# A change to a kernel

A Trainium2 kernel in raw Bass. Each change is traced through the code before it is run; then its result is given, and at the end why.

## The inputs

From the reference program:

~~~python
kernel_name = 'mk_conv_seq_d2_conv_nchw512_367a32'
~~~

The reference program's inputs, by name, type and shape:

~~~text
x: float32 [8, 512, 32, 32]
L0_conv_gn1_scale: float32 [512]
L0_conv_gn1_bias: float32 [512]
L0_conv_w_qkv: float32 [1536, 512]
L0_conv_b_qkv: float32 [1536]
L0_conv_w_proj: float32 [512, 512]
L0_conv_b_proj: float32 [512]
L0_conv_gn2_scale: float32 [512]
L0_conv_gn2_bias: float32 [512]
L1_conv_v_qkv: float32 [1536, 512]
L1_conv_g_qkv: float32 [1536]
L1_conv_v_out: float32 [512, 512]
L1_conv_g_out: float32 [512]
~~~

## The kernel

This version passes the check below. Parts that the changes do not touch are left out, as marked.

~~~python
import concourse.bass as bass
from concourse import mybir
from contextlib import ExitStack
B, C, N = 8, 512, 1024
HEADS = 8
CH = C // HEADS
P = 128
KB = C // P
NT = N // P
HALF = 512
PAIRS = HEADS // 2
UNITS0 = HEADS * 2
UNITS = UNITS0 + 2
STEPS0 = 4 * UNITS0
GN_EPS = 1e-5
RMS_EPS = 1e-4
RES = 2.0 ** -0.5
f32 = mybir.dt.float32
f32r = mybir.dt.float32r
# ... lines 20 to 44 stand in the diff
    ctx = ExitStack()
    with ctx:
# ... lines 47 to 50 left out
        def sem(name):
            return ctx.enter_context(nc.semaphore(name))
        d_wv = nc.dram_tensor("d_wv", [P, 4096], f32)
        d_wp = nc.dram_tensor("d_wp", [P, 4096], f32)
        d_qk = nc.dram_tensor("d_qk", [PAIRS, P, 2048], f32)
# ... lines 56 to 58 left out
        X = sb("X", [P, KB, N])
        XA = sb("XA", [P, KB, N])
        HH = sb("HH", [P, KB, N], f32r)
        HL = sb("HL", [P, KB, N], f32r)
        VT = sb("VT", [P, NT, N], f32r)
        ST = sb("ST", [P, 10, N], f32r)
        PB = sb("PB", [P, 8, N])
        PT = sb("PT", [P, 4, 2, HALF], f32r)
        W = [sb("W0", [P, 4096], f32r), sb("W1", [P, 4096], f32r)]
# ... lines 68 to 70 left out
        ones = sb("ones", [P, P])
# ... lines 72 to 74 left out
        mv = small[:, 48:56].rearrange("p (k s) -> p k s", k=KB)
        gmean, dev, wvar = small[:, 56:60], small[:, 60:64], small[:, 64:68]
        veps, rstd, coefA = small[:, 68:72], small[:, 72:76], small[:, 76:80]
        coefT, coefB = small[:, 80:84], small[:, 84:88]
# ... lines 79 to 83 left out
        bq, bk, bv = vec[:, 0:4], vec[:, 4:8], vec[:, 8:12]
        gs1, gb1, gs2, gb2, bp = (vec[:, 12 + 4 * i:16 + 4 * i] for i in range(5))
        g_l1 = vec[:, 32:48]
# ... lines 87 to 97 stand in the diff
            return ST[:, 6 + 2 * kind + part, :]
        w_full = [w[:, :].rearrange("p (h k n) -> p h k n", h=2, k=KB) for w in W]
        def w_qk(pair):
            w = W[1 if pair < 2 else 0][:, 2048 * (pair % 2):2048 * (pair % 2) + 2048]
            return w.rearrange("p (h k n) -> p h k n", h=2, k=KB)
# ... lines 103 to 118 left out
        s_dve_step = sem("dve_step")
        s_expo_set = sem("s_expo_set")
        s_const_set = sem("const_set")
        s_x_next = sem("x_next")
# ... lines 123 to 128 left out
        s_stack_a = sem("stack_a")
        s_stack_b = sem("stack_b")
        s_out_done = sem("out_done")
        s_big_full = sem("big_full")
        s_big_hi = sem("big_hi")
        s_v_ready = sem("v_ready")
        s_nat_ready = sem("nat_ready")
# ... lines 136 to 140 left out
        s_exp_done = sem("exp_done")
# ... lines 142 to 144 left out
        s_a_done = sem("a_done")
        s_a_hi = sem("a_hi")
        s_a_lo = sem("a_lo")
        s_a_lo_last = sem("s_a_lo_last")
        s_pr_ready = sem("pr_ready")
        s_gn_mean = sem("gn_mean")
# ... lines 151 to 161 stand in the diff
        s_r_ready = sem("r_ready")
        s_y_ready = sem("y_ready")
# ... lines 164 to 170 left out
        ld_qk = [sem(f"ld_qk{i}") for i in range(PAIRS)]
# ... lines 172 to 181 left out
        def product_parts(i):
            k = i % KB
            if i // KB == 0:
                return [(slice(0, HALF), 1.0)]
# ... lines 186 to 193 stand in the diff
            eng.sem_inc(s_waited, 1)
        def src_x(b):
            return x[b].rearrange("(k p) n -> p k n", p=P)
        @block.sync
        def _(sp):
# ... lines 199 to 213 left out
            for i in range(2):
                sp.dma_start(XA[:, i, :], wqk_t[2 + i]).then_inc(s_in_l0, 16)
            sp.wait_ge(s_split_lo, 6)
            sp.dma_start(d_wv[:], W[0][:].bitcast(f32)).then_inc(s_stored_l0, 16)
            sp.dma_start(d_wp[:], W[1][:].bitcast(f32)).then_inc(s_stored_l0, 16)
# ... lines 219 to 221 left out
            sp.dma_start(XA[:], src_x(0)).then_inc(s_x_next, 16)
            for i, dst in enumerate((d_u, d_m, d_g)):
                sp.wait_ge(s_prod_lo, KB * (i + 1))
                sp.dma_start(dst[:], product_stage(i).bitcast(f32)).then_inc(s_stored_l1, 16)
# ... lines 226 to 235 stand in the diff
                    own_wait(sp)
                moves = [("q", 64 * head, 0, 0), ("q", 64 - 64 * head, 0, 1)]
                moves += [("kh", q, 1, 0) for q in (0, 64)] + [("kl", q, 1, 1) for q in (0, 64)]
                for kind, to, what, part in moves:
                    sp.dma_start(stack(kind, head)[to:to + 64, :].bitcast(f32),
                                 unstacked(what, part)[rows, :].bitcast(f32))\
                      .then_inc(s_stack, 16)
# ... lines 243 to 256 stand in the diff
                stack_head(b, 1, 0)
                sp.dma_start(W[1][:].bitcast(f32), d_wp[:]).then_inc(s_ld_wp, 16)
# ... lines 259 to 262 left out
                sp.dma_start(W[0][:].bitcast(f32), d_g[:]).then_inc(s_ld_g, 16)
                stack_head(b, 3, 1)
                sp.wait_ge(s_big_full, big_count(b, ("proj", KB - 1)))
# ... lines 266 to 279 stand in the diff
                for j in range(8):
                    sp.wait_ge(s_y_out, b * 8 + j + 1 + CREDIT)
                    own_wait(sp)
                    c, e = j // 4, j % 4
                    sp.dma_start(out[b].rearrange("(k p) n -> p k n", p=P)[:, e, HALF * c:HALF * c + HALF],
                                 X[:, e, HALF * c:HALF * c + HALF]).then_inc(s_out_done, 16)
# ... lines 286 to 288 left out
        def _(pe):
            mm = nc.tensor.matmul
            def split_product(dst, stat, mov, ks):
                n, i = 3 * len(ks), 0
                for k in ks:
                    for sp_, mp_ in ((0, 0), (0, 1), (1, 0)):
                        last = mm(dst, stat(sp_, k), mov(mp_, k), start=(i == 0), stop=(i == n - 1))
                        i += 1
                return last
            def group_means(n, tile, operand, ready):
                pe.wait_ge(ready, n)
                mm(tile[:, 0:KB], gavg[:], operand, start=True, stop=True).then_inc(s_big_full, 1)
# ... lines 301 to 317 left out
            for i in range(KB):
# ... lines 319 to 322 left out
                last.then_inc(s_big_full, 1)
            pe.wait_ge(s_in_vec, 48)
            pe.wait_ge(s_prod_lo, SETUP_BIG - 1)
            group_means(1, big[0], mv[:, :, 0], s_gn_mean)
            pe.wait_ge(s_prod_lo, SETUP_BIG)
            group_means(1, big[1], wvar, s_gn_var)
# ... lines 329 to 338 stand in the diff
                        pe.wait_ge(reader, b * per + k + (2 if kind in ("gna", "gnb") else 1))
                    else:
                        pe.wait_ge(s_gn_veps, 2 * b + 1)
# ... lines 342 to 361 stand in the diff
                        pe.wait_ge(s_p_norm, b * 72 + 4 * u + 4)
                    if n >= 2:
                        pe.wait_ge(s_pt_ready, b * 144 + n - 1)
                    for t in range(4):
                        last = nc.tensor.transpose(tps[n % 2][:, P * t:P * t + P],
                                                   PB[:, 4 * (u % 2) + t, P * s:P * s + P], ident[:])
                    last.then_inc(s_t_full, 1)
                def values0(n):
# ... lines 370 to 376 stand in the diff
                        else:
                            pe.wait_ge(s_a_done, b * 16 + u - 1)
                    pe.wait_ge(s_pt_ready, b * 144 + n + 1)
                    for part in range(2):
# ... lines 381 to 384 left out
                def scores0(u, tb):
                    head = u // 2 % 2
                    if tb == 0 and u % 2 == 0:
                        pe.wait_ge((s_stack_a, s_stack_b)[head], (b * PAIRS + u // 4 + 1) * 96)
                    t = released(("s", 4 * u + tb))
                    tok = P * (4 * (u % 2) + tb)
                    for half in range(2):
                        cols = slice(HALF * half, HALF * half + HALF)
                        for i, kind in enumerate(("kh", "kl")):
                            last = mm(t[:, cols], stack("q", head)[:, tok:tok + P], stack(kind, head)[:, cols],
# ... lines 395 to 413 stand in the diff
                    if n > 0:
                        values0(n - 2)
                        values0(n - 1)
# ... lines 417 to 426 stand in the diff
                                last = mm(t[:, cols], w_full[1][:, wp, k, P * o:P * o + P], (HH, HL)[ap][:, k, cols],
                                          start=(k == 0 and i == 0), stop=(k == PAIRS - 1 and i == 2))
                    return last
# ... lines 430 to 437 stand in the diff
                    project_out(released(("proj", o)), o, range(PAIRS)).then_inc(s_big_full, 1)
                group_means(2 * b + 2, released(("gna", 0)), mv[:, :, 0], s_gn_mean)
                group_means(2 * b + 2, released(("gnb", 0)), wvar, s_gn_var)
# ... lines 441 to 446 stand in the diff
                    last.then_inc(s_big_full, 1)
                def project_vp(s):
                    t = released(("u", s))
                    split_product(t[:, 0:HALF], lambda h, k: (HH, HL)[h][:, k, P * s:P * s + P],
# ... lines 451 to 467 stand in the diff
                pe.wait_ge(s_ld_u, b * 16 + 16)
                for s in range(3):
                    project_vp(s)
                t = released(("r", 0))
                pe.wait_ge(s_diag_ready, b + 1)
                for half in range(2):
                    cols = slice(HALF * half, HALF * half + HALF)
                    last = mm(t[:, cols], ones[:], PB[:, 0, cols], start=True, stop=True)
                last.then_inc(s_big_full, 1)
                for s in range(3, NT):
                    project_vp(s)
                def scores1(i):
                    t = released(("s1", i))
                    for half in range(2):
                        cols = slice(HALF * half, HALF * half + HALF)
# ... lines 483 to 505 left out
                for c in range(2):
# ... lines 507 to 525 stand in the diff
            each_batch(pe, body)
        @block.scalar
        def _(act):
            act_fn = nc.scalar.activation
# ... lines 530 to 542 left out
            def product_hi(i):
# ... lines 544 to 546 left out
                for cols, factor in product_parts(i):
                    at = HALF * (i % KB)
# ... lines 549 to 556 left out
            act.wait_ge(s_q_scaled, PAIRS)
# ... lines 558 to 562 left out
            def norm_hi(n):
                for k in range(KB):
                    act.wait_ge(s_hn_f, n * 4 + k + 1)
                    act_fn(HH[:, k, :], XA[:, k, :], ACT.Copy).then_inc(s_hn_hi, 1)
# ... lines 567 to 586 stand in the diff
                    act.wait_ge(s_row_max, b * 64 + 4 * u + tb + 1)
                    i = 4 * (u % 2) + tb
                    act_fn(PB[:, i, :], t[:], ACT.Exp, bias=negmax[:, i:i + 1], accum_out=rowsum[:, i:i + 1])\
                        .then_inc(s_exp_done, 1)
                def pt_hi(u, s):
                    n = 8 * u + s
                    act.wait_ge(s_t_full, b * 144 + n + 1)
                    act_fn(pt_slot(u, s)[:, 0, :], tps[n % 2][:], ACT.Copy).then_inc(s_pt_hi, 1)
                def corr(u):
                    act.wait_ge(s_o_full, b * 24 + u + 1 + CREDIT)
                    if u:
# ... lines 598 to 616 stand in the diff
                    if tb == 2 and u >= 2:
# ... lines 618 to 638 stand in the diff
                    act_fn(ST[:, k, :], t[:], ACT.Copy).then_inc(s_big_hi, 1)
                act.wait_ge(s_diag_ready, b + 1)
                for s in range(NT):
                    t = full(("u", s))
                    act_fn(VT[:, s, 0:HALF], t[:, 0:HALF], ACT.Copy, scale=rcol[:, s:s + 1])\
                        .then_inc(s_big_hi, 1)
                def exps1(i):
                    act.wait_ge(s_neg_ready, b * 8 + i + 1)
                    act_fn(PB[:, i, :], PB[:, i, :], ACT.Exp, bias=negmax[:, i:i + 1], scale=rcol[:, i:i + 1],
                           accum_out=rowsum[:, i:i + 1]).then_inc(s_exp_done, 1)
                for i in range(4):
                    exps1(i)
                for c in range(2):
                    for tb in range(4):
                        pt_hi(UNITS0 + c, 2 * tb)
# ... lines 654 to 661 stand in the diff
            nc.gpsimd.memset(expo[:, 0:8], 0.5)
# ... lines 663 to 671 left out
            def group_rstd(n):
                pool.wait_ge(s_gn_veps, n)
                nc.gpsimd.tensor_tensor(rstd, veps, expo[:, 8:12], ALU.pow).then_inc(s_gn_rstd, 1)
            group_rstd(1)
            def body(b, last_batch):
                def normalise(n):
                    i = n % 8
                    pool.wait_ge(s_recip_done, b * 72 + n + 1)
# ... lines 680 to 712 stand in the diff
            V = nc.vector
            links = [0, 0]
            def link(instruction):
                instruction.then_inc(s_dve_step, 1)
                links[1] += 1
                dve.wait_ge(s_dve_step, links[0] + links[1])
            dve.sem_inc(s_y_out, CREDIT)
            dve.wait_ge(s_in_vec, 48)
            for n, rows in ((1, range(8, 12)), (2, range(0, 8))):
                dve.wait_ge(s_norm_pow, n)
                cols = slice(rows.start, rows.stop)
# ... lines 724 to 728 left out
            def product_lo(i):
                dve.wait_ge(s_prod_hi, i + 1)
                for cols, factor in product_parts(i):
                    at = HALF * (i % KB)
# ... lines 733 to 752 left out
            for i in range(PAIRS):
                dve.wait_ge(s_split_hi, i + 3)
                V.tensor_tensor(VT[:, 2 * i + 1, :], XA[:, (2, 3, 0, 1)[i], :], VT[:, 2 * i, :].bitcast(f32),
                                ALU.subtract).then_inc(s_split_lo, 1)
            for i in range(KB, 2 * KB):
                product_lo(i)
            def channel_stats(k):
                V.bn_stats(stats[:, k, 0:6], XA[:, k, 0:HALF])
                link(V.bn_stats(stats[:, k, 6:12], XA[:, k, HALF:N]))
                own_wait(dve)
                return V.bn_aggr(mv[:, k, :], stats[:, k, :])
            def group_var(tile, full_at):
                dve.wait_ge(s_big_full, full_at)
                link(V.tensor_copy(gmean, tile[:, 0:KB]))
# ... lines 767 to 785 stand in the diff
                     .then_inc(s_hn_ready, 1)
            dve.wait_ge(s_x_next, 16)
            for k in range(KB):
                last = channel_stats(k)
            last.then_inc(s_gn_mean, 1)
            for i in range(2 * KB, SETUP_BIG):
# ... lines 792 to 815 stand in the diff
                    dve.wait_ge(s_big_full, at(("s", 4 * u + tb)))
                    V.tensor_reduce(negmax[:, i:i + 1], tile(("s", 4 * u + tb))[:], axis=AX.X, op=ALU.max,
                                    negate=True).then_inc(s_row_max, 1)
                def recip(u, tb):
                    i = 4 * (u % 2) + tb
                    dve.wait_ge(s_exp_done, b * 72 + 4 * u + tb + 1)
                    V.reciprocal(rinv[:, i:i + 1], rowsum[:, i:i + 1]).then_inc(s_recip_done, 1)
                def pt_lo(u, s):
                    n = 8 * u + s
                    dve.wait_ge(s_pt_hi, b * 144 + n + 1)
                    V.tensor_tensor(pt_slot(u, s)[:, 1, :], tps[n % 2][:], pt_slot(u, s)[:, 0, :].bitcast(f32),
                                    ALU.subtract).then_inc(s_pt_ready, 1)
                def head_out(u):
                    dve.wait_ge(s_corr_done, b * 16 + u + 1)
                    r = slice(64 * (u // 2 % 2), 64 * (u // 2 % 2) + 64)
                    pair, c = u // 4, u % 2
# ... lines 832 to 880 stand in the diff
                     .then_inc(s_y_ready, 1)
                def vp_lo(s):
                    dve.wait_ge(s_big_hi, hi_count(b, ("u", s)))
# ... lines 884 to 888 left out
                dve.wait_ge(s_big_full, at(("sum", 0)))
# ... lines 890 to 910 left out
                    V.tensor_tensor_reduce(out=PB[:, i, :], in0=tile(("s1", i))[:], in1=RB[:], scale=1.0,
                                           scalar=NEG, op0=ALU.mult, op1=ALU.max,
                                           accum_out=rowmax1[:, i:i + 1]).then_inc(s_s1_ready, 1)
                def recip1(i):
                    dve.wait_ge(s_exp_done, b * 72 + 64 + i + 1)
                    V.reciprocal(rinv[:, i:i + 1], rowsum[:, i:i + 1]).then_inc(s_recip_done, 1)
                def layer_out(j):
                    c, e = j // 4, j % 4
                    dve.wait_ge(s_o_full, b * 24 + UNITS0 + j + 1 + CREDIT)
                    xs = X[:, e, HALF * c:HALF * c + HALF]
                    V.scalar_tensor_tensor(xs, ops[j % 2][:], wscale[:, 12 + e:13 + e], xs, ALU.mult, ALU.add)\
                     .then_inc(s_y_out, 1)
                for i in range(4):
# ... lines 924 to 964 stand in the diff
def kernel(**inputs):
# ... lines 966 to 998 left out
~~~

## The check

Each version is built for the chip and then run in the instruction-level simulator with its race detector on. The run must end, and the outputs must be finite and agree with the reference within bounds. A version can fail by a data race, a semaphore race, a deadlock, NaN or inf, wrong values, a read of memory that it has not written, or a refusal by the build. The simulator fills memory that was never written with NaN and refuses most reads of bytes that still belong to an earlier tile.

## Change 1, to the kernel above

~~~diff
--- before.py
+++ after.py
@@ -20,25 +20,33 @@
 ACT = mybir.ActivationFunctionType
 ALU = mybir.AluOpType
 AX = mybir.AxisListType
-BIG = [("v", 0), ("v", 1), ("qk", 0), ("qk", 1), ("v", 2), ("v", 3), ("v", 4)]
+QK_STEPS = (5, 7, 9, 11)
+def qk_part(step):
+    if step % 16 in QK_STEPS and step < STEPS0 - 16:
+        return 4 * (step // 16 + 1) + QK_STEPS.index(step % 16)
+    return None
+def a_parts(step):
+    return [divmod(i, 2) for i, at in enumerate(A_STEPS) if at == step]
+A_STEPS = (47, 49, 51, 53, 57, 60)
+BIG = [("v", 0)] + [("qk", j) for j in range(4)] + [("v", 1), ("v", 2), ("v", 3)]
 for _step in range(STEPS0):
-    if _step % 16 in (4, 8) and _step < STEPS0 - 16:
-        BIG.append(("qk", 2 * (_step // 16 + 1) + (_step % 16 - 4) // 4))
+    if qk_part(_step) is not None:
+        BIG.append(("qk", qk_part(_step)))
     BIG.append(("s", _step))
-    if _step < 3:
-        BIG.append(("v", 5 + _step))
 BIG += [("proj", k) for k in range(KB)] + [("gna", 0), ("gnb", 0)] + [("g", k) for k in range(KB)]
 BIG += [("y", 0), ("y", 1), ("sum", 0), ("y", 2), ("y", 3), ("u", 0), ("u", 1), ("u", 2), ("r", 0)]
-BIG += [("u", s) for s in range(3, NT)] + [("s1", t) for t in range(8)] + [("gna", 1), ("gnb", 1)]
+BIG += [("u", s) for s in range(3, NT)] + [("s1", t) for t in range(5)]
+BIG += [("gna", 1), ("s1", 5), ("gnb", 1), ("s1", 6), ("s1", 7)]
 NBIG = len(BIG)
 assert NBIG % 2 == 0
 HI = [key for key in BIG if key[0] in ("v", "qk", "y", "u")]
-BIG_AT = {name: i for i, name in enumerate(BIG)}
+BIG_LAST = [key for key in BIG if key not in (("gna", 1), ("gnb", 1))]
 SETUP_BIG = 3 * KB
 BIG_BASE = SETUP_BIG + 2
-DVE_LINKS = 23
+DVE_LINKS = 24
 SCALE0 = float(CH) ** -0.5
 SCALE1 = float(C) ** -0.5
+XC_PARTS = [(0, slice(0, HALF)), (0, slice(HALF, N))] + [(k, slice(0, N)) for k in range(1, KB)]
 LAG = 5
 CREDIT = 1
 def build(nc, x, wv_t, wp_t, wqk_t, v_qkv, v_out, wo_t, vecs, consts, out):
@@ -87,11 +95,15 @@
         big = [ps("big0", N), ps("big1", N)]
         tps = [ps("tps0", HALF), ps("tps1", HALF)]
         ops = [ps("ops0", HALF), ps("ops1", HALF)]
-        PT1 = W[1][:, :].rearrange("p (s h n) -> p s h n", s=4, h=2)
+        PT1 = W[1][:, 2048:4096].rearrange("p (s h n) -> p s h n", s=2, h=2)
         def pt_slot(u, s):
             if u < UNITS0:
                 return PT[:, s % 4, :, :]
-            return PT[:, s, :, :] if s < 4 else PT1[:, s - 4, :, :]
+            if s < 4:
+                return PT[:, s, :, :]
+            return ST[:, s + 4, :].rearrange("p (h n) -> p h n", h=2) if s < 6 else PT1[:, s - 6, :, :]
+        def v_heads(i):
+            return VT[:, 2 * i:2 * i + 2, :].rearrange("p t n -> p (t n)").rearrange("p (q x d) -> p q x d", x=4, d=CH)
         def stack(kind, head):
             return ST[:, {"q": 0, "kh": 2, "kl": 4}[kind] + head, :]
         def unstacked(kind, part):
@@ -151,11 +163,13 @@
         s_gn_var = sem("gn_var")
         s_gn_veps = sem("gn_veps")
         s_gn_rstd = sem("gn_rstd")
+        s_coef_b = sem("coef_b")
         s_res_sum = sem("res_sum")
         s_xc_ready = sem("xc_ready")
         s_xc_hi = sem("xc_hi")
         s_xc_lo = sem("xc_lo")
         s_prod_ready = sem("prod_ready")
+        s_prod_sum = sem("prod_sum")
         s_ms_done = sem("ms_done")
         s_rms_done = sem("rms_done")
         s_diag_ready = sem("diag_ready")
@@ -186,8 +200,10 @@
             if i // KB == 1:
                 return [(slice(0, HALF), SCALE1)]
             return [(slice(P * k, P * k + P), 1.0)] + ([(slice(P * k + P, HALF), 2.0)] if k < KB - 1 else [])
+        def big_at(b, key):
+            return (BIG_LAST if isinstance(b, int) else BIG).index(key)
         def big_count(b, key):
-            return BIG_BASE + b * NBIG + BIG_AT[key] + 1
+            return BIG_BASE + b * NBIG + big_at(b, key) + 1
         def hi_count(b, key):
             return b * len(HI) + HI.index(key) + 1
         def own_wait(eng):
@@ -226,10 +242,11 @@
             sp.wait_ge(s_stored_l0, 96)
             sp.wait_ge(s_stored_l1, 48)
             sp.dma_start(W[0][:].bitcast(f32), d_wv[:]).then_inc(s_ld_wv, 16)
+            sp.dma_start(w_qk(0).rearrange("p h k n -> p (h k n)").bitcast(f32), d_qk[0]).then_inc(ld_qk[0], 16)
             def stack_head(b, pair, head):
                 rows = slice(64 * head, 64 * head + 64)
                 s_stack = (s_stack_a, s_stack_b)[head]
-                sp.wait_ge(s_nat_ready, b * 8 + 2 * pair + 2)
+                sp.wait_ge(s_nat_ready, b * 16 + 4 * pair + 4)
                 own_wait(sp)
                 if pair:
                     sp.wait_ge(s_big_full, big_count(b, ("s", 16 * (pair - 1) + 8 * head + 7)))
@@ -243,14 +260,13 @@
             def body(b, last):
                 sp.wait_ge(s_o_full, b * 24 + CREDIT)
                 own_wait(sp)
-                for i in (0, 1):
-                    sp.dma_start(w_qk(i).rearrange("p h k n -> p (h k n)").bitcast(f32), d_qk[i]).then_inc(ld_qk[i], 16)
+                sp.dma_start(w_qk(1).rearrange("p h k n -> p (h k n)").bitcast(f32), d_qk[1]).then_inc(ld_qk[1], 16)
                 stack_head(b, 0, 0)
                 stack_head(b, 0, 1)
                 sp.wait_ge(s_out_done, (b * 8 + CREDIT) * 16)
                 own_wait(sp)
                 sp.dma_start(X[:], src_x(b)).then_inc(s_x_res, 16)
-                sp.wait_ge(s_big_full, big_count(b, ("v", NT - 1)))
+                sp.wait_ge(s_big_full, big_count(b, ("v", NT // 2 - 1)))
                 own_wait(sp)
                 for i in (2, 3):
                     sp.dma_start(w_qk(i).rearrange("p h k n -> p (h k n)").bitcast(f32), d_qk[i]).then_inc(ld_qk[i], 16)
@@ -266,14 +282,18 @@
                 own_wait(sp)
                 sp.dma_start(W[1][:].bitcast(f32), d_m[:]).then_inc(s_ld_m, 16)
                 if not last:
-                    sp.wait_ge(s_xc_ready, b * KB + KB)
-                    sp.wait_ge(s_xc_hi, b * KB + KB)
+                    sp.wait_ge(s_xc_ready, (b + 1) * len(XC_PARTS))
+                    sp.wait_ge(s_xc_hi, (b + 1) * len(XC_PARTS))
                     own_wait(sp)
                     sp.dma_start(XA[:], src_x(b + 1)).then_inc(s_x_next, 16)
                 sp.wait_ge(s_big_full, big_count(b, ("g", KB - 1)))
                 own_wait(sp)
                 sp.dma_start(W[0][:].bitcast(f32), d_u[:]).then_inc(s_ld_u, 16)
                 if not last:
+                    sp.wait_ge(s_big_full, big_count(b, ("y", KB - 1)))
+                    own_wait(sp)
+                    sp.dma_start(w_qk(0).rearrange("p h k n -> p (h k n)").bitcast(f32), d_qk[0])\
+                      .then_inc(ld_qk[0], 16)
                     sp.wait_ge(s_big_full, big_count(b, ("u", NT - 1)))
                     own_wait(sp)
                     sp.dma_start(W[0][:].bitcast(f32), d_wv[:]).then_inc(s_ld_wv, 16)
@@ -329,10 +349,10 @@
             pe.wait_ge(s_const_set, 1)
             def body(b, last_batch):
                 def released(key):
-                    i = BIG_AT[key]
+                    i = big_at(b, key)
                     if i >= 2:
-                        kind, k = BIG[i - 2]
-                        reader, per = {"v": (s_v_ready, 8), "qk": (s_nat_ready, 8), "s": (s_exp_done, 72),
+                        kind, k = (BIG_LAST if last_batch else BIG)[i - 2]
+                        reader, per = {"v": (s_v_ready, 4), "qk": (s_nat_ready, 16), "s": (s_exp_done, 72),
                                        "proj": (s_pr_ready, 4), "gna": (s_gn_var, 2), "gnb": (s_gn_veps, 2),
                                        "g": (s_prod_ready, 4), "sum": (s_ms_done, 1), "r": (s_r_ready, 1),
                                        "y": (s_y_ready, 4), "u": (s_vp_ready, 8), "s1": (s_s1_ready, 8)}[kind]
@@ -342,20 +362,21 @@
                     return big[i % 2]
                 pe.wait_ge(s_hn_ready, b * KB + KB)
                 pe.wait_ge(s_ld_wv, b * 16 + 16)
-                def project_v(s):
-                    t = released(("v", s))
-                    split_product(t[:, 0:HALF], lambda h, k: (HH, HL)[h][:, k, P * s:P * s + P],
-                                  lambda h, k: w_full[0][:, h, k, :], range(KB)).then_inc(s_big_full, 1)
+                def project_v(i):
+                    t = released(("v", i))
+                    for s in (2 * i, 2 * i + 1):
+                        last = split_product(t[:, HALF * (s % 2):HALF * (s % 2) + HALF],
+                                             lambda h, k: (HH, HL)[h][:, k, P * s:P * s + P],
+                                             lambda h, k: w_full[0][:, h, k, :], range(KB))
+                    last.then_inc(s_big_full, 1)
                 def project_qk(j):
-                    pair, what = j // 2, j % 2
-                    if what == 0:
+                    pair, what, half = j // 4, j % 4 // 2, j % 2
+                    if j % 4 == 0:
                         pe.wait_ge(ld_qk[pair], b * 16 + 16)
                     t = released(("qk", j))
-                    for half in range(2):
-                        cols = slice(HALF * half, HALF * half + HALF)
-                        last = split_product(t[:, cols], lambda h, k: w_qk(pair)[:, h, k, P * what:P * what + P],
-                                             lambda h, k: (HH, HL)[h][:, k, cols], range(KB))
-                    last.then_inc(s_big_full, 1)
+                    cols = slice(HALF * half, HALF * half + HALF)
+                    split_product(t[:, 0:HALF], lambda h, k: w_qk(pair)[:, h, k, P * what:P * what + P],
+                                  lambda h, k: (HH, HL)[h][:, k, cols], range(KB)).then_inc(s_big_full, 1)
                 def transposes(u, s):
                     n = 8 * u + s
                     if s == 0:
@@ -370,7 +391,7 @@
                     u, s = n // 8, n % 8
                     if s == 0:
                         if u == 0:
-                            pe.wait_ge(s_v_ready, b * 8 + 8)
+                            pe.wait_ge(s_v_ready, b * 4 + 4)
                             pe.wait_ge(s_y_out, b * 8 + CREDIT)
                         elif u == 1:
                             pe.wait_ge(s_y_out, b * 8 + CREDIT)
@@ -395,19 +416,16 @@
                                       start=(i == 0), stop=(i == 1))
                     last.then_inc(s_big_full, 1)
                 project_v(0)
-                project_v(1)
-                project_qk(0)
-                project_qk(1)
-                for s in (2, 3, 4):
-                    project_v(s)
+                for j in range(4):
+                    project_qk(j)
+                for i in (1, 2, 3):
+                    project_v(i)
                 for step in range(STEPS0 + LAG):
                     u, tb, n = step // 4, step % 4, 2 * (step - LAG)
-                    if step % 16 in (4, 8) and step < STEPS0 - 16:
-                        project_qk(2 * (step // 16 + 1) + (step % 16 - 4) // 4)
+                    if qk_part(step) is not None:
+                        project_qk(qk_part(step))
                     if step < STEPS0:
                         scores0(u, tb)
-                    if step < 3:
-                        project_v(5 + step)
                     if n >= 0:
                         transposes(n // 8, n % 8)
                         transposes(n // 8, n % 8 + 1)
@@ -417,10 +435,13 @@
                 values0(8 * UNITS0 - 2)
                 values0(8 * UNITS0 - 1)
                 pe.wait_ge(s_ld_wp, b * 16 + 16)
-                pe.wait_ge(s_a_hi, b * 4 + 3)
-                pe.wait_ge(s_a_lo, b * 3 + 3)
+                pe.wait_ge(s_a_hi, b * 8 + 6)
+                pe.wait_ge(s_a_lo, b * 6 + 6)
                 def project_out(t, o, pairs):
                     for half in range(2):
+                        if o == 0 and pairs == [PAIRS - 1]:
+                            pe.wait_ge(s_a_hi, b * 8 + 7 + half)
+                            pe.wait_ge(s_a_lo_last, b * 2 + 1 + half)
                         cols = slice(HALF * half, HALF * half + HALF)
                         for k in pairs:
                             for i, (wp, ap) in enumerate(((0, 0), (0, 1), (1, 0))):
@@ -430,8 +451,6 @@
                 tiles = [released(("proj", o)) for o in range(2)]
                 for o in range(2):
                     project_out(tiles[o], o, range(PAIRS - 1))
-                pe.wait_ge(s_a_hi, b * 4 + 4)
-                pe.wait_ge(s_a_lo_last, b + 1)
                 for o in range(2):
                     project_out(tiles[o], o, [PAIRS - 1]).then_inc(s_big_full, 1)
                 for o in (2, 3):
@@ -441,6 +460,10 @@
                 def from_x1(kind, k, slot, blocks=range(KB)):
                     t = released((kind, k))
                     for half in range(2):
+                        if kind == "g" and (k or half):
+                            pe.wait_ge(s_xc_lo, b * len(XC_PARTS) + k + 2)
+                        elif kind == "g":
+                            pe.wait_ge(s_xc_lo, b * len(XC_PARTS) + 1)
                         cols = slice(HALF * half, HALF * half + HALF)
                         last = split_product(t[:, cols], lambda h, j: w_full[slot][:, h, j, P * k:P * k + P],
                                              lambda h, j: (HH, HL)[h][:, j, cols], blocks)
@@ -451,17 +474,14 @@
                                   lambda h, k: w_full[0][:, h, k, :], range(KB)).then_inc(s_big_full, 1)
                 pe.wait_ge(s_ld_g, b * 16 + 16)
                 for k in range(KB):
-                    pe.wait_ge(s_xc_lo, b * 4 + k + 1)
                     from_x1("g", k, 0, range(k + 1))
                 pe.wait_ge(s_ld_m, b * 16 + 16)
                 from_x1("y", 0, 1)
                 from_x1("y", 1, 1)
                 t = released(("sum", 0))
-                pe.wait_ge(s_prod_ready, b * 4 + 4)
+                pe.wait_ge(s_prod_sum, b + 1)
                 for s in range(NT):
-                    for k in range(KB):
-                        last = mm(t[:, s:s + 1], PB[:, 4 + k, P * s:P * s + P], ones[:, 0:1],
-                                  start=(k == 0), stop=(k == KB - 1))
+                    last = mm(t[:, s:s + 1], PB[:, 4, P * s:P * s + P], ones[:, 0:1], start=True, stop=True)
                 last.then_inc(s_big_full, 1)
                 from_x1("y", 2, 1)
                 from_x1("y", 3, 1)
@@ -507,19 +527,19 @@
                     for tb in range(4):
                         if c == 0:
                             scores1(4 + tb)
+                            if tb == 0 and not last_batch:
+                                group_means(2 * b + 3, released(("gna", 1)), mv[:, :, 0], s_gn_mean)
+                            if tb == 1 and not last_batch:
+                                group_means(2 * b + 3, released(("gnb", 1)), wvar, s_gn_var)
                         transposes(UNITS0 + c, 2 * tb)
                         transposes(UNITS0 + c, 2 * tb + 1)
                         if tb:
                             for s in (2 * tb - 2, 2 * tb - 1):
                                 values1(c, 0, s)
                                 values1(c, 1, s)
-                    if c == 0 and not last_batch:
-                        group_means(2 * b + 3, released(("gna", 1)), mv[:, :, 0], s_gn_mean)
                     for s in (6, 7):
                         values1(c, 0, s)
                         values1(c, 1, s)
-                    if c == 1 and not last_batch:
-                        group_means(2 * b + 3, released(("gnb", 1)), wvar, s_gn_var)
                     for e in (2, 3):
                         for s in range(8):
                             values1(c, e, s)
@@ -567,20 +587,20 @@
             norm_hi(0)
             def body(b, last_batch):
                 def full(key):
-                    i = BIG_AT[key]
-                    act.wait_ge(s_big_full, BIG_BASE + b * NBIG + i + 1)
-                    return big[i % 2]
-                def v_hi(s):
-                    t = full(("v", s))
-                    act_fn(VT[:, s, :].rearrange("p (q x d) -> p q x d", q=PAIRS, x=4)[:, :, 0:4:3, :],
-                           t[:, 0:HALF].rearrange("p (q x d) -> p q x d", q=PAIRS, x=2), ACT.Copy)\
+                    act.wait_ge(s_big_full, big_count(b, key))
+                    return big[big_at(b, key) % 2]
+                def v_hi(i):
+                    t = full(("v", i))
+                    act_fn(v_heads(i)[:, :, 0:4:3, :], t[:, :].rearrange("p (q x d) -> p q x d", x=2, d=CH), ACT.Copy)\
                         .then_inc(s_big_hi, 1)
                 def qk_hi(j):
                     t = full(("qk", j))
-                    if j >= 2:
-                        act.wait_ge(s_stack_a, (b * PAIRS + j // 2) * 96)
-                        act.wait_ge(s_stack_b, (b * PAIRS + j // 2) * 96)
-                    act_fn(unstacked(j % 2, 0), t[:], ACT.Identity, bias=(bq, bk)[j % 2][:, j // 2:j // 2 + 1])\
+                    pair, what, half = j // 4, j % 4 // 2, j % 2
+                    if pair:
+                        act.wait_ge(s_stack_a, (b * PAIRS + pair) * 96)
+                        act.wait_ge(s_stack_b, (b * PAIRS + pair) * 96)
+                    act_fn(unstacked(what, 0)[:, HALF * half:HALF * half + HALF], t[:, 0:HALF], ACT.Identity,
+                           bias=(bq, bk)[what][:, pair:pair + 1])\
                         .then_inc(s_big_hi, 1)
                 def exps(u, tb):
                     t = full(("s", 4 * u + tb))
@@ -598,19 +618,19 @@
                         act.wait_ge(s_a_done, b * 16 + u)
                     lo, to = ((64, 0), (0, 64))[u // 2 % 2]
                     act_fn(RB[to:to + 64, 0:HALF], ops[u % 2][lo:lo + 64, :], ACT.Copy).then_inc(s_corr_done, 1)
-                def a_hi(pair):
-                    act.wait_ge(s_a_done, b * 16 + 4 * pair + 4)
-                    act_fn(HH[:, pair, :], XA[:, pair, :], ACT.Copy).then_inc(s_a_hi, 1)
+                def a_hi(pair, half):
+                    act.wait_ge(s_a_done, b * 16 + 4 * pair + half + 3)
+                    cols = slice(HALF * half, HALF * half + HALF)
+                    act_fn(HH[:, pair, cols], XA[:, pair, cols], ACT.Copy).then_inc(s_a_hi, 1)
                 v_hi(0)
-                v_hi(1)
-                qk_hi(0)
-                qk_hi(1)
-                for s in (2, 3, 4):
-                    v_hi(s)
+                for j in range(4):
+                    qk_hi(j)
+                for i in (1, 2, 3):
+                    v_hi(i)
                 for step in range(STEPS0 + LAG):
                     u, tb, n = step // 4, step % 4, 2 * (step - LAG)
-                    if step % 16 in (4, 8) and step < STEPS0 - 16:
-                        qk_hi(2 * (step // 16 + 1) + (step % 16 - 4) // 4)
+                    if qk_part(step) is not None:
+                        qk_hi(qk_part(step))
                     if n >= 0:
                         pt_hi(n // 8, n % 8)
                         pt_hi(n // 8, n % 8 + 1)
@@ -618,21 +638,22 @@
                         corr(u - 2)
                     if step < STEPS0:
                         exps(u, tb)
-                    if step < 3:
-                        v_hi(5 + step)
-                    if tb == 3 and 13 <= u < 16:
-                        a_hi(u - 13)
+                    for part in a_parts(step):
+                        a_hi(*part)
+                a_hi(3, 0)
                 corr(UNITS0 - 1)
-                a_hi(3)
+                a_hi(3, 1)
                 for o in range(KB):
                     t = full(("proj", o))
                     if o == 0:
-                        act.wait_ge(s_a_lo, b * 3 + 3)
-                        act.wait_ge(s_a_lo_last, b + 1)
+                        act.wait_ge(s_a_lo, b * 6 + 6)
+                        act.wait_ge(s_a_lo_last, b * 2 + 2)
                     act_fn(XA[:, o, :], t[:], ACT.Identity, bias=bp[:, o:o + 1]).then_inc(s_pr_ready, 1)
-                for k in range(KB):
-                    act.wait_ge(s_res_sum, b * 4 + k + 1)
-                    act_fn(HH[:, k, :], XA[:, k, :], ACT.Identity, bias=coefB[:, k:k + 1], scale=RES)\
+                for i, (k, cols) in enumerate(XC_PARTS):
+                    act.wait_ge(s_res_sum, b * len(XC_PARTS) + i + 1)
+                    if i == 0:
+                        act.wait_ge(s_coef_b, b + 1)
+                    act_fn(HH[:, k, cols], XA[:, k, cols], ACT.Identity, bias=coefB[:, k:k + 1], scale=RES)\
                         .then_inc(s_xc_hi, 1)
                 for k in range(KB):
                     t = full(("y", k))
@@ -654,8 +675,8 @@
                         pt_hi(UNITS0 + c, 2 * tb + 1)
                         if c == 0:
                             exps1(4 + tb)
-                if not last_batch:
-                    norm_hi(b + 1)
+                    if c == 0 and not last_batch:
+                        norm_hi(b + 1)
             each_batch(act, body)
         @block.gpsimd
         def _(pool):
@@ -680,33 +701,36 @@
                     own_wait(pool)
                     nc.gpsimd.tensor_scalar(PB[:, i, :], PB[:, i, :], rinv[:, i:i + 1], 1.0, ALU.mult, ALU.mult)\
                       .then_inc(s_p_norm, 1)
-                def a_lo(pair):
-                    pool.wait_ge(s_a_hi, b * 4 + pair + 1)
-                    nc.gpsimd.tensor_tensor(HL[:, pair, :], XA[:, pair, :], HH[:, pair, :].bitcast(f32),
+                def a_lo(pair, half):
+                    pool.wait_ge(s_a_hi, b * 8 + 2 * pair + half + 1)
+                    cols = slice(HALF * half, HALF * half + HALF)
+                    nc.gpsimd.tensor_tensor(HL[:, pair, cols], XA[:, pair, cols], HH[:, pair, cols].bitcast(f32),
                                             ALU.subtract).then_inc(s_a_lo, 1)
                 for n in range(4 * UNITS0):
                     normalise(n)
-                    if n % 4 == 2 and n // 4 in (14, 15):
-                        a_lo(n // 4 - 14)
-                a_lo(2)
+                    for part in a_parts(n):
+                        a_lo(*part)
                 group_rstd(2 * b + 2)
-                for k in range(KB):
-                    pool.wait_ge(s_res_sum, b * 4 + k + 1)
+                pool.wait_ge(s_coef_b, b + 1)
+                for i, (k, cols) in enumerate(XC_PARTS):
+                    pool.wait_ge(s_res_sum, b * len(XC_PARTS) + i + 1)
                     own_wait(pool)
-                    nc.gpsimd.tensor_scalar(X[:, k, :], XA[:, k, :], RES, coefB[:, k:k + 1], ALU.mult, ALU.add)\
+                    nc.gpsimd.tensor_scalar(X[:, k, cols], XA[:, k, cols], RES, coefB[:, k:k + 1], ALU.mult, ALU.add)\
                       .then_inc(s_xc_ready, 1)
                 pool.wait_ge(s_ms_done, b + 1)
                 nc.gpsimd.tensor_tensor(rms, mean_sq, expo[:, 0:8], ALU.pow).then_inc(s_rms_done, 1)
                 for i in range(8):
+                    if i == 4:
+                        normalise(64 + 3)
                     pool.wait_ge(s_s1_ready, b * 8 + i + 1)
                     own_wait(pool)
                     nc.gpsimd.tensor_scalar(negmax[:, i:i + 1], rowmax1[:, i:i + 1], rcol[:, i:i + 1], -1.0,
                                             ALU.mult, ALU.mult).then_inc(s_neg_ready, 1)
-                    if i:
+                    if i == 6 and not last_batch:
+                        group_rstd(2 * b + 3)
+                    if i and i != 4:
                         normalise(64 + i - 1)
                 normalise(71)
-                if not last_batch:
-                    group_rstd(2 * b + 3)
             each_batch(pool, body)
         @block.vector
         def _(dve):
@@ -767,19 +791,19 @@
                 link(V.tensor_tensor(dev, mv[:, :, 0], gmean, ALU.subtract))
                 link(V.tensor_tensor(dev, dev, dev, ALU.mult))
                 V.tensor_tensor(wvar, dev, mv[:, :, 1], ALU.add).then_inc(s_gn_var, 1)
-            def group_coefs(n, tile, full_at, scale, bias, times):
+            def group_veps(tile, full_at):
                 dve.wait_ge(s_big_full, full_at)
                 V.tensor_scalar(veps, tile[:, 0:KB], GN_EPS, None, ALU.add).then_inc(s_gn_veps, 1)
+            def group_coefs(n, scale, bias):
                 dve.wait_ge(s_gn_rstd, n)
                 link(V.tensor_tensor(coefA, rstd, scale, ALU.mult))
                 link(V.tensor_tensor(coefT, gmean, coefA, ALU.mult))
-                link(V.tensor_tensor(coefB, bias, coefT, ALU.subtract))
-                if times != 1.0:
-                    link(V.tensor_scalar(coefB, coefB, times, None, ALU.mult))
-            def norm_split(n):
+                return V.tensor_tensor(coefB, bias, coefT, ALU.subtract)
+            def norm_f32():
                 for k in range(KB):
                     V.tensor_scalar(XA[:, k, :], XA[:, k, :], coefA[:, k:k + 1], coefB[:, k:k + 1],
                                     ALU.mult, ALU.add).then_inc(s_hn_f, 1)
+            def norm_lo(n):
                 for k in range(KB):
                     dve.wait_ge(s_hn_hi, n * 4 + k + 1)
                     V.tensor_tensor(HL[:, k, :], XA[:, k, :], HH[:, k, :].bitcast(f32), ALU.subtract)\
@@ -792,24 +816,29 @@
                 product_lo(i)
             dve.wait_ge(s_gn_mean, 1)
             group_var(big[0], SETUP_BIG + 1)
-            group_coefs(1, big[1], SETUP_BIG + 2, gs1, gb1, 1.0)
-            norm_split(0)
+            group_veps(big[1], SETUP_BIG + 2)
+            link(group_coefs(1, gs1, gb1))
+            norm_f32()
+            norm_lo(0)
             links_before = links[1]
             def body(b, last_batch):
                 links[0], links[1] = links_before + b * DVE_LINKS, 0
                 def at(key):
                     return big_count(b, key)
                 def tile(key):
-                    return big[BIG_AT[key] % 2]
-                def v_lo(s):
-                    dve.wait_ge(s_big_hi, hi_count(b, ("v", s)))
-                    v = VT[:, s, :].rearrange("p (q x d) -> p q x d", q=PAIRS, x=4)
-                    V.tensor_tensor(v[:, :, 1:3, :], tile(("v", s))[:, 0:HALF].rearrange("p (q x d) -> p q x d", q=PAIRS, x=2),
+                    return big[big_at(b, key) % 2]
+                def v_lo(i):
+                    dve.wait_ge(s_big_hi, hi_count(b, ("v", i)))
+                    v = v_heads(i)
+                    V.tensor_tensor(v[:, :, 1:3, :], tile(("v", i))[:].rearrange("p (q x d) -> p q x d", x=2, d=CH),
                                     v[:, :, 0:4:3, :].bitcast(f32), ALU.subtract).then_inc(s_v_ready, 1)
                 def qk_lo(j):
+                    pair, what, half = j // 4, j % 4 // 2, j % 2
                     dve.wait_ge(s_big_hi, hi_count(b, ("qk", j)))
-                    V.scalar_tensor_tensor(unstacked(j % 2, 1), tile(("qk", j))[:], (bq, bk)[j % 2][:, j // 2:j // 2 + 1],
-                                           unstacked(j % 2, 0).bitcast(f32), ALU.add, ALU.subtract)\
+                    cols = slice(HALF * half, HALF * half + HALF)
+                    V.scalar_tensor_tensor(unstacked(what, 1)[:, cols], tile(("qk", j))[:, 0:HALF],
+                                           (bq, bk)[what][:, pair:pair + 1],
+                                           unstacked(what, 0)[:, cols].bitcast(f32), ALU.add, ALU.subtract)\
                      .then_inc(s_nat_ready, 1)
                 def row_max(u, tb):
                     i = 4 * (u % 2) + tb
@@ -832,49 +861,60 @@
                     V.scalar_tensor_tensor(XA[r, pair, HALF * c:HALF * c + HALF], ops[u % 2][r, :], bv[r, pair:pair + 1],
                                            RB[r, 0:HALF], ALU.add, ALU.add).then_inc(s_a_done, 1)
                 v_lo(0)
-                v_lo(1)
-                qk_lo(0)
-                qk_lo(1)
-                for s in (2, 3, 4):
-                    v_lo(s)
+                for j in range(4):
+                    qk_lo(j)
+                for i in (1, 2, 3):
+                    v_lo(i)
                 for step in range(STEPS0 + LAG):
                     u, tb, n = step // 4, step % 4, 2 * (step - LAG)
-                    if step % 16 in (4, 8) and step < STEPS0 - 16:
-                        qk_lo(2 * (step // 16 + 1) + (step % 16 - 4) // 4)
+                    if qk_part(step) is not None:
+                        qk_lo(qk_part(step))
                     if 1 <= step <= STEPS0:
                         recip((step - 1) // 4, (step - 1) % 4)
                     if step < STEPS0:
                         row_max(u, tb)
-                    if step < 3:
-                        v_lo(5 + step)
                     if n >= 0:
                         pt_lo(n // 8, n % 8)
                         pt_lo(n // 8, n % 8 + 1)
                     if tb == 2 and u >= 2:
                         head_out(u - 2)
-                head_out(UNITS0 - 1)
-                dve.wait_ge(s_a_hi, b * 4 + 4)
-                V.tensor_tensor(HL[:, 3, :], XA[:, 3, :], HH[:, 3, :].bitcast(f32), ALU.subtract)\
-                 .then_inc(s_a_lo_last, 1)
+                for half in range(2):
+                    if half:
+                        head_out(UNITS0 - 1)
+                    dve.wait_ge(s_a_hi, b * 8 + 7 + half)
+                    cols = slice(HALF * half, HALF * half + HALF)
+                    V.tensor_tensor(HL[:, 3, cols], XA[:, 3, cols], HH[:, 3, cols].bitcast(f32), ALU.subtract)\
+                     .then_inc(s_a_lo_last, 1)
                 for k in range(KB):
                     dve.wait_ge(s_pr_ready, b * 4 + k + 1)
                     last = channel_stats(k)
                 last.then_inc(s_gn_mean, 1)
                 dve.wait_ge(s_gn_mean, 2 * b + 2)
                 group_var(tile(("gna", 0)), at(("gna", 0)))
-                group_coefs(2 * b + 2, tile(("gnb", 0)), at(("gnb", 0)), gs2, gb2, RES)
+                group_veps(tile(("gnb", 0)), at(("gnb", 0)))
+                link(group_coefs(2 * b + 2, gs2, gb2))
+                V.tensor_scalar(coefB, coefB, RES, None, ALU.mult).then_inc(s_coef_b, 1)
                 dve.wait_ge(s_x_res, b * 16 + 16)
-                for k in range(KB):
-                    V.scalar_tensor_tensor(XA[:, k, :], XA[:, k, :], coefA[:, k:k + 1], X[:, k, :], ALU.mult, ALU.add)\
-                     .then_inc(s_res_sum, 1)
-                    if k >= 2:
-                        xc_lo(b, k - 2)
-                xc_lo(b, KB - 2)
-                xc_lo(b, KB - 1)
+                for i, (k, cols) in enumerate(XC_PARTS):
+                    V.scalar_tensor_tensor(XA[:, k, cols], XA[:, k, cols], coefA[:, k:k + 1], X[:, k, cols],
+                                           ALU.mult, ALU.add).then_inc(s_res_sum, 1)
+                    if i >= 2:
+                        xc_lo(b, i - 2)
+                xc_lo(b, len(XC_PARTS) - 2)
+                xc_lo(b, len(XC_PARTS) - 1)
                 for k in range(KB):
                     dve.wait_ge(s_big_full, at(("g", k)))
                     V.tensor_tensor(PB[:, 4 + k, :], tile(("g", k))[:], X[:, k, :], ALU.mult)\
                      .then_inc(s_prod_ready, 1)
+                    if k:
+                        dve.wait_ge(s_prod_ready, b * 4 + k + 1)
+                        if k > 1:
+                            dve.wait_ge(s_dve_step, links[0] + links[1])
+                        total = V.tensor_tensor(PB[:, 4, :], PB[:, 4, :], PB[:, 4 + k, :], ALU.add)
+                        if k < KB - 1:
+                            total.then_inc(s_dve_step, 1)
+                            links[1] += 1
+                total.then_inc(s_prod_sum, 1)
                 def y_lo(k):
                     dve.wait_ge(s_big_hi, hi_count(b, ("y", k)))
                     V.tensor_tensor(ST[:, 4 + k, :], tile(("y", k))[:], ST[:, k, :].bitcast(f32), ALU.subtract)\
@@ -924,41 +964,46 @@
                     scaled_max(i)
                     if i:
                         recip1(i - 1)
+                    if not last_batch:
+                        if i == 0:
+                            dve.wait_ge(s_x_next, (b + 2) * 16)
+                        last = channel_stats(i)
+                if not last_batch:
+                    last.then_inc(s_gn_mean, 1)
                 recip1(3)
                 for tb in range(4):
                     scaled_max(4 + tb)
-                    if not last_batch:
-                        if tb == 0:
-                            dve.wait_ge(s_x_next, (b + 2) * 16)
-                        last = channel_stats(tb)
-                        if tb == 3:
-                            last.then_inc(s_gn_mean, 1)
+                    if not last_batch and tb == 0:
+                        dve.wait_ge(s_gn_mean, 2 * b + 3)
+                        group_var(tile(("gna", 1)), at(("gna", 1)))
+                    if not last_batch and tb == 2:
+                        group_veps(tile(("gnb", 1)), at(("gnb", 1)))
                     pt_lo(UNITS0, 2 * tb)
                     pt_lo(UNITS0, 2 * tb + 1)
                     recip1(4 + tb)
+                    if not last_batch and tb == 2:
+                        group_coefs(2 * b + 3, gs1, gb1).then_inc(s_dve_step, 1)
+                        links[1] += 1
                 layer_out(0)
                 layer_out(1)
                 if not last_batch:
-                    dve.wait_ge(s_gn_mean, 2 * b + 3)
-                    group_var(tile(("gna", 1)), at(("gna", 1)))
+                    dve.wait_ge(s_dve_step, links[0] + links[1])
+                    norm_f32()
                 layer_out(2)
+                if not last_batch:
+                    norm_lo(b + 1)
                 layer_out(3)
                 for s in range(NT):
                     pt_lo(UNITS0 + 1, s)
-                if not last_batch:
-                    group_coefs(2 * b + 3, tile(("gnb", 1)), at(("gnb", 1)), gs1, gb1, 1.0)
-                layer_out(4)
-                layer_out(5)
-                if not last_batch:
-                    norm_split(b + 1)
-                layer_out(6)
-                layer_out(7)
+                for j in range(4, 8):
+                    layer_out(j)
                 if not last_batch:
                     assert links[1] == DVE_LINKS, links[1]
-            def xc_lo(b, k):
-                dve.wait_ge(s_xc_hi, b * 4 + k + 1)
-                dve.wait_ge(s_xc_ready, b * 4 + k + 1)
-                V.tensor_tensor(HL[:, k, :], X[:, k, :], HH[:, k, :].bitcast(f32), ALU.subtract)\
+            def xc_lo(b, i):
+                k, cols = XC_PARTS[i]
+                dve.wait_ge(s_xc_hi, b * len(XC_PARTS) + i + 1)
+                dve.wait_ge(s_xc_ready, b * len(XC_PARTS) + i + 1)
+                V.tensor_tensor(HL[:, k, cols], X[:, k, cols], HH[:, k, cols].bitcast(f32), ALU.subtract)\
                  .then_inc(s_xc_lo, 1)
             each_batch(dve, body)
 NEG = -3.0e38
~~~

### Trace

1. The hunks, in order.
 - Constants: BIG is reordered with `qk` split into halves and `v` paired. BIG_LAST, QK_STEPS, A_STEPS and XC_PARTS are new, and DVE_LINKS becomes 24.
 - PT1 shrinks to W[1][:, 2048:4096], pt slots 4 and 5 go to ST rows 8 and 9, and `v_heads` is added.
 - Semaphores s_coef_b and s_prod_sum are added, and `big_at` replaces BIG_AT.
 - SP: w_qk(0) is prefetched, and the nat_ready and XC counts change.
 - PE: new ring readers, v and qk projections, project_out and from_x1 waits, a one-row sum, and earlier gna/gnb.
 - ACT: v_hi, qk_hi, a_hi in halves, XC parts, and norm_hi after c=0.
 - Pool: a_lo halves, the normalise(67) position, and group_rstd at i=6.
 - DVE: split group_coefs and norm functions, pairwise product sum, earlier stats and norm.

2. Ring size. BIG holds 8 + (64+12) + 10 + 9 + 5 + 5 + 5 = 118 entries, which is even, and BIG_BASE = 14 is even, so parity repeats across batches. `project_v(0)`, qk 0..3, v 1..3 match the list. At step 5 the list has qk4 then s5, and PE does the same. HI has 4+16+4+8 = 32 entries, and ACT's order of big_hi increments matches.

3. Does the last batch index correctly? `big_at` picks BIG_LAST by `isinstance(b, int)`, while `released` picks it by `last_batch`. Both agree if only the peeled last batch has an int. each_batch is left out, so that point cannot be read. BIG_LAST omits gna1 and gnb1, which PE also skips there.

4. Ring release at the start of a batch. For i<2 PE waits only `pe.wait_ge(s_gn_veps, 2 * b + 1)`, but the last two tiles are now s1 6 and s1 7, and group_veps comes at tb=2, before scaled_max(7). Could qk0 overwrite slot 1 while DVE reads s1 7? Before project_v(0), PE passes `pe.wait_ge(s_hn_ready, b * KB + KB)`. Those increments come from norm_lo, behind scaled_max(7) on DVE's in-order queue. Ordered.

5. Other releases. v: b*4+k+1. qk: b*16+k+1. gna1 follows s1 3, waiting s1_ready b*8+4. gnb1 follows gna1: gn_var b*2+1+2 = 2b+3. s1 7 follows gnb1: gn_veps 2b+3. Setup contributes 1 and layer zero reaches 2b+2, so the values fit.

6. v shapes. VT[:, 2i:2i+2] gives 2048 elements, q=8, x=4, d=64. The tile gives 1024, q=8, x=2. ACT writes x 0 and 3, DVE writes x 1 and 2. Each s writes one half of t, hence one bank per matmul.

7. Weights. pair 0 is in W[1][:, 0:2048], pair 1 in the upper half. The first load of pair 0 follows s_stored_l0 96 and s_stored_l1 48, so the stores from W are over. In body b the reload waits for ("y", 3), the last reader of d_m, giving ld_qk[0] (b+2)*16; the next batch waits (b+1)*16+16, the same number. PT1 uses only the upper half, so pt slots 6 and 7 cannot touch the prefetch. w_qk(1) waits s_o_full b*24+CREDIT, after all values1. d_wp follows stack_head(b, 1, 0), whose nat_ready is b*16+8, so pairs 0 and 1 are projected. Pairs 2 and 3 enter W[0] after ("v", 3).

8. ST rows 8 and 9. y uses rows 0..7. Rows 8/9 held unstacked k; the last stack DMA is waited for by PE before scores, and t_full carries that order to ACT. In the next batch qk_hi(2) waits for a big_full that PE posts after values1. pt_hi(17, s) waits a t_full behind all unit 16 values. No overlap.

9. qk halves. Pair p waits stack_a/b (b*4+p)*96, all of pair p-1. stack_head waits nat_ready b*16+4*pair+4. Last part is at step 43.

10. a parts. Half 0 of pair p is complete after unit 4p+2, a_done 4p+3, matching `half + 3`; half 1 gives 4p+4. (0,0) at step 47 overwrites HH after qk15, whose tile ACT has read at step 43. (2,1) at step 60 needs a_done 12, posted at step 54. At n=57 Pool waits for ACT step 57, whose pt_hi(104) needs p_norm 56, already made. At n=53, pt_hi(96) needs 52. No cycle. After the loop ACT's a_hi(3,0) needs a_done 15, from step 66. DVE then makes the first low half, head_out(15), and the second. PE waits a_hi 7/8 and lo_last 1/2; `range(3) == [3]` is false, so the first pass skips these.

11. XC parts. g0 half 0 waits xc_lo 1, half 1 waits 2, g1 3, g2 4, g3 5. ACT and Pool wait for s_coef_b, and coefA is linked. A later coefB write follows xc_lo, which waited for both readers. SP's x_next uses (b+1)*5 on both. HH and HL were last read by project_out, complete before gna is full.

12. Product sum. The Trainium skill, on VectorE, says its DRAIN does not make a same-engine read-after-write safe. k=1 waits s_prod_ready b*4+2, covering PB4 and PB5. k=2 and 3 also wait s_dve_step for the previous total. The last total posts s_prod_sum, which PE awaits. Each PE column is one start=True matmul and nothing accumulates, so cleared bits cost nothing.

13. DVE_LINKS. Old printed: 4+3+4 and 4+3+3 = 21, so 2 lie in unseen lines. New: 4+3+3, 2 for the sum, 4+3+3 = 22; plus 2 is 24. The final coefB counts once and is waited for before norm_f32.

14. Layer one order. DVE takes stats for i 0..3 after x_next (b+2)*16, then posts gn_mean 2b+3. PE issues scores1(4), gna1, transposes. Those need p_norm 68: Pool's normalise(67) precedes its wait for s1_ready 5, and recip1(3) precedes scaled_max(4). At tb=1 PE sends gnb1 after gn_var. At tb=2 DVE posts veps; Pool at i=6 posts neg 7 first, then rstd; recip1(6) has its exp, then coefs pass. Pool covers 64..71 once each. The chain advances.

15. Early normalisation. If scores1 reads HH/HL (lines left out), is norm_hi too early? ACT reaches it after exps1(7), which requires neg_ready 8, s1_ready 8, hence scores1(7) complete. norm_lo follows scaled_max(7) and waits hn_hi. norm_f32 waits only for coefs; ACT's block on hn_f needs layer_out(0) and (1), whose unit 16 inputs ACT has already made. It ends.

16. No fault is found. The riskiest access is qk0 into the bank pair of s1 7, closed by the hn_ready wait; next is HH rewritten early, closed by exps1(7). What remains is unseen code: each_batch and any leftover use of BIG_AT. The forecast is a pass.

Verdict before the run: it passes the check (chance of passing: 85 in 100).

### Result

The version passed the check.

## Why change 1 passed

A near version deadlocked:

~~~text
DeadlockException: Deadlock detected!
simulate(): machine quiescent with 44 timeline(s) still parked — deadlock:
  core 0 I-10904: parked on SemWait { wait: SyncWait { sync_type: semaphore, id: 138, ant_name: Some("exp_done"), wait_mode: sem_ge_reg, wait_value: None, wait_reg: Some("DVE_tmp_10901") }, receive_overhead_ns: 7 }
  core 0 I-263: parked on SemWait { wait: SyncWait { sync_type: semaphore, id: 169, ant_name: Some("y_out"), wait_mode: sem_ge_reg, wait_value: None, wait_reg: Some("SP_tmp_260") }, receive_overhead_ns: 0 }
[cut]
~~~

From that version to this one (the hunks that bear on the fault; 2 others are left out):

~~~diff
--- before.py
+++ after.py
@@ -723,10 +723,10 @@
                     if i == 4:
                         normalise(64 + 3)
-                        if not last_batch:
-                            group_rstd(2 * b + 3)
                     pool.wait_ge(s_s1_ready, b * 8 + i + 1)
                     own_wait(pool)
                     nc.gpsimd.tensor_scalar(negmax[:, i:i + 1], rowmax1[:, i:i + 1], rcol[:, i:i + 1], -1.0,
                                             ALU.mult, ALU.mult).then_inc(s_neg_ready, 1)
+                    if i == 6 and not last_batch:
+                        group_rstd(2 * b + 3)
                     if i and i != 4:
                         normalise(64 + i - 1)
@@ -792,7 +792,8 @@
                 link(V.tensor_tensor(dev, dev, dev, ALU.mult))
                 V.tensor_tensor(wvar, dev, mv[:, :, 1], ALU.add).then_inc(s_gn_var, 1)
-            def group_coefs(n, tile, full_at, scale, bias):
+            def group_veps(tile, full_at):
                 dve.wait_ge(s_big_full, full_at)
                 V.tensor_scalar(veps, tile[:, 0:KB], GN_EPS, None, ALU.add).then_inc(s_gn_veps, 1)
+            def group_coefs(n, scale, bias):
                 dve.wait_ge(s_gn_rstd, n)
                 link(V.tensor_tensor(coefA, rstd, scale, ALU.mult))
@@ -975,9 +978,11 @@
                         group_var(tile(("gna", 1)), at(("gna", 1)))
                     if not last_batch and tb == 2:
-                        group_coefs(2 * b + 3, tile(("gnb", 1)), at(("gnb", 1)), gs1, gb1).then_inc(s_dve_step, 1)
-                        links[1] += 1
+                        group_veps(tile(("gnb", 1)), at(("gnb", 1)))
                     pt_lo(UNITS0, 2 * tb)
                     pt_lo(UNITS0, 2 * tb + 1)
                     recip1(4 + tb)
+                    if not last_batch and tb == 2:
+                        group_coefs(2 * b + 3, gs1, gb1).then_inc(s_dve_step, 1)
+                        links[1] += 1
                 layer_out(0)
                 layer_out(1)
~~~

The riskiest place is the early normalisation, where Pool and DVE wait on each other within one batch. The rule comes from the code: Pool may wait for `s_gn_veps` at 2b+3 only after it has issued every negmax that DVE needs to reach that increment.

DVE makes the increment at tb=2, after `recip1(4)` and `recip1(5)`. These need `exps1(4)` and `exps1(5)`, hence `s_neg_ready` b*8+5 and b*8+6.

In the near version Pool called `group_rstd(2 * b + 3)` at i=4, before negmax 4. Pool waited for veps, DVE waited in `recip1(4)` for `s_exp_done` b*72+69, and ACT waited for `s_neg_ready` b*8+5, which Pool had not reached.

The message shows a DVE register wait on `exp_done`, which is likely this `recip1(4)`. SP on `y_out` follows, because no layer_out is reached. The Pool and ACT waits are not in the printed part.

Here `if i == 6 and not last_batch:` stands after negmax 6. To get there Pool needs `s_s1_ready` b*8+7, posted by `scaled_max(6)`, and for its `normalise(64 + i - 1)` at i=5 the `recip1(4)`; DVE issues both before `group_veps`, so the chain ends. Splitting off `group_veps` lets DVE do two pt_lo and `recip1(6)` before it waits for rstd. By the code the joined form at tb=2 would also advance with Pool at i=6 (not run).

On a chip. No chip run of this version is shown, and a pass in the simulator leaves that open.

The trace in hindsight. The forecast was right. Step 14 decided it: it placed Pool's rstd after "neg 7" and DVE's veps at tb=2, though it did not follow `recip1(4)` back to `s_neg_ready` b*8+5, the link that broke the near version. Step 16 instead ranked the bank of s1 7 as riskiest. Recounted, 118 ring entries, 32 HI entries, 24 links and a_done 12 at step 54 all hold. Step 3 rested on the left-out each_batch, step 13 took two links from unseen lines, and step 15 assumed what the left-out part of scores1 reads. The pass settles, for the simulator, that the last-batch indexing and the link count agree.

To carry over. When a cross-engine wait is moved earlier in an in-order stream, list what that engine has not yet issued and check that the awaited increment does not sit behind a wait on any of it; here the negmax that `recip1(4)` needs through the exponentials.
